# A change to a kernel

A Trainium2 kernel in Tile for eight cores. Each change is traced through the code before it is run; then its result is given, and at the end why.

## The inputs

From the reference program:

~~~python
kernel_name = 'mk_xattn_ffn_d1_seqx_r4_ec5ece'
~~~

The reference program's inputs, by name, type and shape, before any split over the cores:

~~~text
x: bfloat16 [8, 512, 256]
ctx_1024: bfloat16 [8, 1601, 256]
L0_xattn_Wq: bfloat16 [256, 256]
L0_xattn_bq: bfloat16 [256]
L0_xattn_Wk: bfloat16 [256, 256]
L0_xattn_bk: bfloat16 [256]
L0_xattn_Wv: bfloat16 [256, 256]
L0_xattn_bv: bfloat16 [256]
L0_xattn_Wo: bfloat16 [256, 256]
L0_xattn_bo: bfloat16 [256]
L0_ffn_w_gate: bfloat16 [704, 256]
L0_ffn_w_up: bfloat16 [704, 256]
L0_ffn_w_down: bfloat16 [256, 704]
~~~

## The kernel

This version passes the check below.

~~~python
from contextlib import ExitStack
import concourse.bass as bass
from concourse import mybir
from concourse.masks import make_identity
F32 = mybir.dt.float32
BF = mybir.dt.bfloat16
I32 = mybir.dt.int32
ALU = mybir.AluOpType
ACTF = mybir.ActivationFunctionType
AX = mybir.AxisListType
ALL = ("core_a", "core_b", "hbm")
B, S, D, SK, H, HD, FI = 8, 512, 256, 1601, 16, 16, 704
NT = 13
HORD = (0, 2, 4, 6, 1, 3, 5, 7)
GROUPS = [list(range(8))]
BIG = float(2**22)
SHRINK = 1.0 + 2.0**-20
def input_shard_spec():
    return {
        "x": (ALL, None, None),
        "ctx_1024": (ALL, None, None),
        "L0_ffn_w_gate": (ALL, None),
        "L0_ffn_w_up": (ALL, None),
        "L0_ffn_w_down": (ALL, None),
    }
def kernel(tc, ins, outs):
    nc = tc.nc
    with tc.sbuf_pool(name="const", bufs=1) as cp, tc.sbuf_pool(
        name="work", bufs=3
    ) as wp, tc.sbuf_pool(name="single", bufs=1) as lp, tc.sbuf_pool(name="pt", bufs=5) as ptp, tc.psum_pool(
        name="psA", bufs=1
    ) as psA, tc.tile_pool(
        name="dr", bufs=1, space=bass.MemoryType.DRAM
    ) as dp:
        _kernel(tc, nc, ins, outs, cp, lp, wp, ptp, psA, dp)
def _kernel(tc, nc, ins, outs, cp, lp, wp, ptp, psA, dp):
    x_d, ctx_d, out_d = ins["x"], ins["ctx_1024"], outs[0]
    ET = mybir.EngineType
    every = {ET.PE, ET.Activation, ET.DVE, ET.Pool}
    es = ExitStack()
    es.enter_context(tc.manual_schedule(engines=every))
    V, A, G, T = nc.vector, nc.scalar, nc.gpsimd, nc.tensor
    xs = cp.tile([128, 4, D], BF, name="xs")
    xsrc = x_d[0].rearrange("(t p) d -> p t d", p=128)
    wnat = {k: cp.tile([128, 2, D], BF, name="n" + k) for k in ("Wq", "Wk", "Wv", "Wo")}
    cx = cp.tile([128, 12, D], BF, name="cx")
    cxl = cp.tile([65, D], BF, name="cxl")
    csrc = ctx_d[0, 0:1536].rearrange("(p t) d -> p t d", t=12)
    bcol = cp.tile([128, 4, 2], BF, name="bcol")
    bo_b = cp.tile([128, D], BF, name="bo_b")
    wsh = cp.tile([128, 3, 11, 16], BF, name="wsh")
    def wload(eng, k):
        eng.dma_start(out=wnat[k][:], in_=ins["L0_xattn_" + k][:, :].rearrange("(b p) d -> p b d", p=128))
    def bload(i, k):
        nc.sync.dma_start(
            out=bcol[:, i], in_=ins["L0_xattn_" + k][:].rearrange("(b p) -> p b", p=128), allow_slow_non_contiguous=True
        )
    nc.sync.dma_start(out=xs[:, 0:2], in_=xsrc[:, 0:2])
    wload(A, "Wk")
    nc.sync.dma_start(out=cx[:, 0:4], in_=csrc[:, 0:4])
    wload(nc.sync, "Wq")
    bload(0, "bq")
    bload(1, "bk")
    wload(nc.sync, "Wv")
    nc.sync.dma_start(out=cx[:, 4:8], in_=csrc[:, 4:8])
    nc.sync.dma_start(out=cx[:, 8:12], in_=csrc[:, 8:12])
    nc.sync.dma_start(out=cxl[:], in_=ctx_d[0, 1536:1601])
    nc.sync.dma_start(out=xs[:, 2:4], in_=xsrc[:, 2:4])
    for i, k in enumerate(("w_gate", "w_up", "w_down")):
        nc.sync.dma_start(
            out=wsh[:, i], in_=ins["L0_ffn_" + k][:, :].flatten().rearrange("(p n c) -> p n c", p=128, c=16)
        )
    wload(nc.sync, "Wo")
    bload(2, "bv")
    nc.sync.dma_start(out=bo_b[:], in_=ins["L0_xattn_bo"][:].unsqueeze(0).to_broadcast([128, D]))
    warm = cp.tile([128, 1], F32, name="warm")
    mhalf = cp.tile([128, 4], F32, name="mhalf")
    G.memset(mhalf[:], -0.5)
    pows = cp.tile([128, 2], F32, name="pows")
    G.memset(pows[:, 0:1], -0.5)
    G.memset(pows[:, 1:2], 0.5)
    A.activation(out=warm[:], in_=mhalf[:, 0:1], func=ACTF.Exp)
    ident = cp.tile([128, 128], BF, name="ident")
    make_identity(nc, ident[:])
    pi = cp.tile([128, 1], I32, name="pi")
    G.iota(pi[:], pattern=[[0, 1]], base=0, channel_multiplier=1)
    vaug = cp.tile([128, NT, H, HD + 1], BF, name="vaug")
    V.tensor_scalar(out=pi[:], in0=pi[:], scalar1=16, scalar2=4, op0=ALU.bitwise_and, op1=ALU.logical_shift_right)
    msk = cp.tile([128, 2], F32, name="msk")
    V.tensor_copy(out=msk[:, 1:2], in_=pi[:])
    V.tensor_scalar(out=msk[:, 0:1], in0=msk[:, 1:2], scalar1=-1.0, scalar2=1.0, op0=ALU.mult, op1=ALU.add)
    bcf = cp.tile([128, 2, 2], F32, name="bcf")
    bqm = cp.tile([128, 2, 2], F32, name="bqm")
    def rstd(mv, n):
        ve = wp.tile([128, 2], F32, name="ve", tag="ve")
        r = wp.tile([128, 2], F32, name="rs", tag="rs")
        G.tensor_scalar(out=ve[:, :n], in0=mv[:, :n, 1], scalar1=1e-5, scalar2=1.0, op0=ALU.add, op1=ALU.mult)
        G.tensor_tensor(out=r[:, :n], in0=ve[:, :n], in1=mhalf[:, :n], op=ALU.pow)
        return r
    xn = cp.tile([128, 4, D], BF, name="xn")
    def ln1(t0):
        st = wp.tile([128, 2, 6], F32, name="st", tag="st")
        mv = wp.tile([128, 2, 2], F32, name="mv", tag="mv")
        for t in range(2):
            V.bn_stats(out=st[:, t], in_=xs[:, t0 + t])
        for t in range(2):
            V.bn_aggr(out=mv[:, t], in_=st[:, t])
        r1 = rstd(mv, 2)
        yield
        for t in range(2):
            V.tensor_scalar(
                out=xn[:, t0 + t], in0=xs[:, t0 + t], scalar1=mv[:, t, 0:1], scalar2=r1[:, t : t + 1], op0=ALU.subtract, op1=ALU.mult
            )
    def act_copy(out, in_):
        A.activation(out=out, in_=in_, func=ACTF.Copy)
    def dve_copy(out, in_):
        V.tensor_copy(out=out, in_=in_)
    wT = {k: cp.tile([128, 2, D], BF, name="T" + k) for k in wnat}
    xnT = cp.tile([128, 2, S], BF, name="xnT")
    qz = cp.tile([128, 2, 2, S], BF, name="qz")
    cT = cp.tile([128, 2, SK], BF, name="cT")
    kT = cp.tile([128, 2, SK], BF, name="kT")
    mstack = ExitStack()
    mpool = None
    def m_tile(shape, dt, name):
        return mpool.tile(shape, dt, name=name, tag="m")
    def wtrans(k, pt, copy):
        ps = pt([128, 2, 256], BF, "wtp")
        for ki in range(2):
            for ob in range(2):
                T.transpose(out=ps[:, ki, ob * 128 : ob * 128 + 128], in_=wnat[k][:, ob, ki * 128 : ki * 128 + 128], identity=ident[:])
        copy(wT[k][:], ps[:])
    def xtrans(t0, pt, copy):
        ps = pt([128, 2, 256], BF, "xtp")
        for ki in range(2):
            for t in range(2):
                T.transpose(out=ps[:, ki, t * 128 : t * 128 + 128], in_=xn[:, t0 + t, ki * 128 : ki * 128 + 128], identity=ident[:])
        copy(xnT[:, :, t0 * 128 : t0 * 128 + 256], ps[:])
    def qproj(b, q0, pt, split):
        ps = pt([128, 256], F32, "qps")
        for ki in range(2):
            T.matmul(ps[:], lhsT=wT["Wq"][:, ki, b * 128 : b * 128 + 128], rhs=xnT[:, ki, q0 : q0 + 256], start=ki == 0, stop=ki == 1)
        V.tensor_scalar(out=qz[:, b, 0, q0 : q0 + 256], in0=ps[:], scalar1=bcf[:, 0, b : b + 1], scalar2=msk[:, 0:1], op0=ALU.add, op1=ALU.mult)
        if split:
            A.activation(out=qz[:, b, 1, q0 : q0 + 256], in_=ps[:], func=ACTF.Identity, scale=msk[:, 1:2], bias=bqm[:, b, 1:2])
        else:
            V.tensor_scalar(out=qz[:, b, 1, q0 : q0 + 256], in0=ps[:], scalar1=bcf[:, 0, b : b + 1], scalar2=msk[:, 1:2], op0=ALU.add, op1=ALU.mult)
    def ctrans(t0, pt, copies):
        nj, m = (2, 128) if t0 < 12 else (1, 65)
        n = (nj - 1) * 128 + m
        ps = pt([128, 2, 256], BF, "ctp")
        for ki in range(2):
            for j in range(nj):
                src = cx[:, t0 + j] if t0 < 12 else cxl[:]
                T.transpose(out=ps[:, ki, j * 128 : j * 128 + m], in_=src[:, ki * 128 : ki * 128 + 128], identity=ident[:m, :m])
        o = t0 * 128
        if len(copies) == 1:
            copies[0](cT[:, :, o : o + n], ps[:, :, :n])
        else:
            for ki in range(2):
                copies[ki](cT[:, ki, o : o + n], ps[:, ki, :n])
    def kproj(t0, b, pt, act):
        n = 256 if t0 < 12 else 65
        o = t0 * 128
        ps = pt([128, 256], F32, "kps")
        for ki in range(2):
            T.matmul(ps[:, :n], lhsT=wT["Wk"][:, ki, b * 128 : b * 128 + 128], rhs=cT[:, ki, o : o + n], start=ki == 0, stop=ki == 1)
        if act:
            A.activation(out=kT[:, b, o : o + n], in_=ps[:, :n], func=ACTF.Identity, bias=bcf[:, 1, b : b + 1])
        else:
            V.tensor_scalar(out=kT[:, b, o : o + n], in0=ps[:, :n], scalar1=bcf[:, 1, b : b + 1], scalar2=None, op0=ALU.add)
    def vproj(t0, b, pt, copy):
        nj, m = (2, 128) if t0 < 12 else (1, 65)
        ps = pt([128, 2, 8, HD], F32, "vps")
        for j in range(nj):
            kk = (t0 + j) * 128
            for ki in range(2):
                T.matmul(
                    ps[:m, j], lhsT=cT[:, ki, kk : kk + m], rhs=wT["Wv"][:, ki, b * 128 : b * 128 + 128], start=ki == 0 and j == 0, stop=ki == 1, skip_group_check=True
                )
        copy(vaug[:m, t0 : t0 + nj, b * 8 : b * 8 + 8, :HD], ps[:m, :nj])
    with tc.psum_pool(name="psP", bufs=6) as psP:
        def p_tile(shape, dt, name):
            return psP.tile(shape, dt, name=name, tag="p")
        ln = ln1(0)
        next(ln)
        G.memset(vaug[:, :, :, HD : HD + 1], 1.0)
        wtrans("Wk", p_tile, act_copy)
        ctrans(0, p_tile, (act_copy,))
        ctrans(2, p_tile, (dve_copy,))
        wtrans("Wq", p_tile, act_copy)
        for _ in ln:
            pass
        V.tensor_copy(out=bcf[:], in_=bcol[:, 0:2])
        V.tensor_tensor(out=bqm[:], in0=bcf[:, 0].unsqueeze(2).to_broadcast([128, 2, 2]), in1=msk[:].unsqueeze(1).to_broadcast([128, 2, 2]), op=ALU.mult)
        kproj(0, 0, p_tile, True)
        kproj(2, 0, p_tile, True)
        xtrans(0, p_tile, dve_copy)
        qproj(0, 0, p_tile, True)
        wtrans("Wv", p_tile, dve_copy)
    def quant_steps(src, dst, nb, floor, tag, wp=wp):
        P = 128
        am = wp.tile([P, nb], F32, name="am", tag="am" + tag)
        sc = wp.tile([P, nb], F32, name="sc", tag="sc" + tag)
        rs = wp.tile([P, nb], F32, name="rq", tag="rq" + tag)
        t = wp.tile([P, nb, 16], F32, name="qt", tag="qt" + tag)
        M = wp.tile([P, nb, 16], F32, name="qM", tag="qM" + tag)
        V.tensor_reduce(out=am[:], in_=src, axis=AX.X, op=ALU.max, apply_absolute_value=True)
        V.tensor_scalar(out=sc[:], in0=am[:], scalar1=1.0 / 6.0, scalar2=floor, op0=ALU.mult, op1=ALU.max)
        V.tensor_scalar(out=rs[:], in0=sc[:], scalar1=SHRINK, scalar2=None, op0=ALU.mult)
        yield
        V.reciprocal(out=rs[:], in_=rs[:])
        V.tensor_tensor(out=t[:], in0=src, in1=rs[:].unsqueeze(2).to_broadcast([P, nb, 16]), op=ALU.mult)
        yield
        V.tensor_scalar(out=M[:].bitcast(I32), in0=t[:].bitcast(I32), scalar1=0x7FFFFFFF, scalar2=None, op0=ALU.bitwise_and)
        V.tensor_scalar(out=M[:], in0=M[:], scalar1=1.0, scalar2=BIG, op0=ALU.max, op1=ALU.mult)
        G.tensor_tensor(out=t[:], in0=t[:], in1=M[:], op=ALU.add)
        G.tensor_tensor(out=t[:], in0=t[:], in1=M[:], op=ALU.subtract)
        G.tensor_tensor(out=dst, in0=t[:], in1=sc[:].unsqueeze(2).to_broadcast([P, nb, 16]), op=ALU.mult)
    def quant(*args):
        for _ in quant_steps(*args):
            pass
    gT = cp.tile([128, 2, 2, FI], BF, name="gT")
    dT = cp.tile([128, 6, D], BF, name="dT")
    gn = [cp.tile([128, 6, D], BF, name="gn%d" % k) for k in range(2)]
    dn = cp.tile([128, 2, FI], BF, name="dn")
    wq_s = cp.tile([128, 528], BF, name="wq_s")
    def weights_gather():
        wall = cp.tile([128, 8, 528], BF, name="wall")
        with tc.collective(replica_groups=GROUPS, shared_outs=[wall[:]], sems=1) as cc:
            inc = cc.remote_dma_broadcast_einops(wall[:], wq_s[:], remote_sem=cc.sems[0], repeat="R p f -> S p R f")
            cc.wait_inc(cc.sems[0], inc, acquire=[wall[:]])
        wd = dp.tile([3, 8, 128, 176], BF, name="wd")
        for k in range(3):
            nc.sync.dma_start(out=wd[k].rearrange("r p f -> p r f"), in_=wall[:, :, k * 176 : k * 176 + 176])
        wfl = wd[:].rearrange("k r p f -> k (r p f)")
        for k in range(2):
            gsrc = wfl[k].rearrange("(o d) -> o d", d=D)
            nc.sync.dma_start(out=gn[k][:, 0:5], in_=gsrc[0:640].rearrange("(t p) d -> p t d", p=128))
            nc.sync.dma_start(out=gn[k][0:64, 5], in_=gsrc[640:704])
        nc.sync.dma_start(out=dn[:], in_=wfl[2].rearrange("(b p i) -> p b i", b=2, p=128))
    def gtrans(k, ki, hh):
        ps = m_tile([128, 384], BF, "gtp")
        n = 384 if hh == 0 else 320
        for t in range(3):
            m = min(128, n - t * 128)
            T.transpose(out=ps[:, t * 128 : t * 128 + m], in_=gn[k][:m, 3 * hh + t, ki * 128 : ki * 128 + 128], identity=ident[:m, :m])
        V.tensor_copy(out=gT[:, ki, k, 384 * hh : 384 * hh + n], in_=ps[:, :n])
    def dtrans(hh):
        ps = m_tile([128, 2, D], BF, "dtp")
        for j in range(2):
            t = 2 * hh + j
            m = 128 if t < 5 else 64
            for b in range(2):
                T.transpose(out=ps[:m, j, b * 128 : b * 128 + 128], in_=dn[:, b, t * 128 : t * 128 + m], identity=ident[:])
        if hh < 2:
            V.tensor_copy(out=dT[:, 2 * hh : 2 * hh + 2], in_=ps[:])
        else:
            V.tensor_copy(out=dT[:, 4], in_=ps[:, 0])
            V.tensor_copy(out=dT[:64, 5], in_=ps[:64, 1])
    crow = cp.tile([128, D], F32, name="crow_sb")
    xr = cp.tile([128, 4, D], F32, name="xr")
    def const_row():
        ps = m_tile([128, D], F32, "crow")
        for ki in range(2):
            T.matmul(ps[:], lhsT=bcol[:, 2, ki : ki + 1].to_broadcast([128, 128]), rhs=wT["Wo"][:, ki], start=ki == 0, stop=ki == 1)
        V.tensor_tensor(out=crow[:], in0=ps[:], in1=bo_b[:], op=ALU.add)
        for t in range(4):
            G.tensor_tensor(out=xr[:, t], in0=xs[:, t], in1=crow[:], op=ALU.add)
    def rest():
        mt, dc = m_tile, dve_copy
        wqs = quant_steps(wsh[:].rearrange("p k n c -> p (k n) c"), wq_s[:].rearrange("p (n c) -> p n c", c=16), 33, 1e-12, "w", lp)
        ln = ln1(2)
        stages = [
            lambda: vproj(0, 0, mt, dc),
            lambda: vproj(2, 0, mt, dc),
            lambda: ctrans(4, mt, (dc,)),
            lambda: ctrans(6, mt, (dc,)),
            lambda: kproj(4, 0, mt, False),
            lambda: (kproj(6, 0, mt, False), next(wqs)),
            lambda: (vproj(4, 0, mt, dc), next(wqs)),
            lambda: (vproj(6, 0, mt, dc), next(wqs, None)),
            lambda: (ctrans(8, mt, (dc,)), weights_gather()),
            lambda: ctrans(10, mt, (dc,)),
            lambda: kproj(8, 0, mt, False),
            lambda: kproj(10, 0, mt, False),
            lambda: vproj(8, 0, mt, dc),
            lambda: vproj(10, 0, mt, dc),
            lambda: (ctrans(12, mt, (dc,)), next(ln)),
            lambda: kproj(12, 0, mt, False),
            lambda: (vproj(12, 0, mt, dc), next(ln, None)),
            lambda: qproj(1, 0, mt, False),
            lambda: kproj(0, 1, mt, False),
            lambda: kproj(2, 1, mt, False),
            lambda: vproj(0, 1, mt, dc),
            lambda: vproj(2, 1, mt, dc),
            lambda: kproj(4, 1, mt, False),
            lambda: kproj(6, 1, mt, False),
            lambda: vproj(4, 1, mt, dc),
            lambda: vproj(6, 1, mt, dc),
            lambda: kproj(8, 1, mt, False),
            lambda: kproj(10, 1, mt, False),
            lambda: vproj(8, 1, mt, dc),
            lambda: vproj(10, 1, mt, dc),
            lambda: (kproj(12, 1, mt, False), vproj(12, 1, mt, dc)),
            lambda: xtrans(2, mt, dc),
            lambda: qproj(0, 256, mt, False),
            lambda: qproj(1, 256, mt, False),
            lambda: wtrans("Wo", mt, dc),
            lambda: const_row(),
        ]
        stages += [(lambda k=k, ki=ki, hh=hh: gtrans(k, ki, hh)) for k in range(2) for ki in range(2) for hh in range(2)]
        stages += [(lambda hh=hh: dtrans(hh)) for hh in range(3)]
        for f in stages:
            f()
            yield 0
    def gather(qt, y):
        ev = cp.tile([128, 8, D], BF, name="every%d" % qt)
        with tc.collective(replica_groups=GROUPS, shared_outs=[ev[:]], sems=1) as cc:
            inc = cc.remote_dma_broadcast_einops(ev[:], y[:], remote_sem=cc.sems[0], repeat="R p f -> S p R f")
            cc.wait_inc(cc.sems[0], inc, acquire=[ev[:]])
        nc.sync.dma_start(out=out_d[:, qt * 128 : qt * 128 + 128, :].rearrange("r p d -> p r d"), in_=ev[:])
    def ffn(qt, O, lag=5):
        def transp(src, o, n):
            ps = m_tile([128, n, 128], BF, "ftp")
            w = src.shape[1] - 128 * (n - 1)
            for i in range(n):
                m = 128 if i < n - 1 else w
                T.transpose(out=ps[:m, i], in_=src[:, i * 128 : i * 128 + m], identity=ident[:])
            if w == 128:
                V.tensor_copy(out=o, in_=ps[:])
            else:
                V.tensor_copy(out=o[:, : n - 1], in_=ps[:, : n - 1])
                V.tensor_copy(out=o[:w, n - 1], in_=ps[:w, n - 1])
        oT = wp.tile([128, 2, 128], BF, name="oT", tag="oT")
        transp(O, oT[:], 2)
        yield 0
        ps = m_tile([128, D], F32, "aps")
        for ki in range(2):
            T.matmul(ps[:], lhsT=oT[:, ki], rhs=wT["Wo"][:, ki], start=ki == 0, stop=ki == 1)
        x2 = wp.tile([128, D], F32, name="x2", tag="x2")
        V.tensor_tensor(out=x2[:], in0=ps[:], in1=xr[:, qt], op=ALU.add)
        st = wp.tile([128, 6], F32, name="st2", tag="st2")
        mv = wp.tile([128, 1, 2], F32, name="mv2", tag="mv2")
        V.bn_stats(out=st[:], in_=x2[:])
        V.bn_aggr(out=mv[:, 0], in_=st[:])
        r = rstd(mv, 1)
        xm = wp.tile([128, 16, 16], F32, name="xm", tag="xm")
        V.tensor_scalar(out=xm[:].rearrange("p a b -> p (a b)"), in0=x2[:], scalar1=mv[:, 0, 0:1], scalar2=r[:, 0:1], op0=ALU.subtract, op1=ALU.mult)
        xq = wp.tile([128, D], BF, name="xq", tag="xq")
        quant(xm[:], xq[:].rearrange("p (a b) -> p a b", b=16), 16, 1e-12, "x")
        yield 4
        xT = wp.tile([128, 2, 128], BF, name="xT", tag="xT")
        transp(xq, xT[:], 2)
        yield 0
        hq = wp.tile([128, FI], BF, name="hq", tag="hq")
        cw = FI // 4
        for o in (0, 2 * cw):
            g_s = wp.tile([128, 2 * cw], F32, name="g_s", tag="g_s")
            a_s = wp.tile([128, 2 * cw], F32, name="a_s", tag="a_s")
            for c in (0, cw):
                ps = m_tile([128, 2, 256], F32, "gu")
                for k in range(2):
                    for ki in range(2):
                        T.matmul(ps[:, k, :cw], lhsT=xT[:, ki], rhs=gT[:, ki, k, o + c : o + c + cw], start=ki == 0 and k == 0, stop=ki == 1, skip_group_check=True)
                V.tensor_copy(out=g_s[:, c : c + cw], in_=ps[:, 0, :cw])
                V.tensor_tensor(out=a_s[:, c : c + cw], in0=g_s[:, c : c + cw], in1=ps[:, 1, :cw], op=ALU.mult)
                if o == 0 or c == 0:
                    yield 0
            h2 = wp.tile([128, 22, 16], F32, name="h2", tag="h2")
            A.activation(out=g_s[:], in_=g_s[:], func=ACTF.Tanh, scale=0.5)
            V.scalar_tensor_tensor(out=h2[:].rearrange("p a b -> p (a b)"), in0=g_s[:], scalar=1.0, in1=a_s[:], op0=ALU.add, op1=ALU.mult)
            quant(h2[:], hq[:, o : o + 2 * cw].rearrange("p (a b) -> p a b", b=16), 22, 2e-12, "h")
        yield lag
        hT = wp.tile([128, 6, 128], BF, name="hT", tag="hT")
        transp(hq[:, 0:384], hT[:, 0:3], 3)
        yield 0
        transp(hq[:, 384:704], hT[:, 3:6], 3)
        yield 0
        ps = m_tile([128, D], F32, "dps")
        for t in range(6):
            m = 128 if t < 5 else 64
            T.matmul(ps[:], lhsT=hT[:m, t], rhs=dT[:m, t], start=t == 0, stop=t == 5)
            if t == 2 and qt == 2:
                yield 0
        y = wp.tile([128, D], BF, name="y", tag="y")
        V.scalar_tensor_tensor(out=y[:], in0=ps[:], scalar=0.5, in1=x2[:], op0=ALU.mult, op1=ALU.add)
        gather(qt, y)
    def make_groups():
        out = []
        for ci, (q0, n) in enumerate(((0, 256), (256, 128), (384, 128))):
            per = 512 // n
            for b in range(2):
                banks = []
                for c in range(3):
                    for hs in (HORD[:4], HORD[4:]):
                        for t0 in range(4 * c, 4 * c + 4, per):
                            for h in hs:
                                banks.append([(h, t0 + j, j * n) for j in range(per)])
                gs = [(banks[i : i + 3], 128, 512) for i in range(0, len(banks), 3)]
                tl = [[(2 * k, 12, 0), (2 * k + 1, 12, n)] for k in range(4)]
                gs += [(tl[0:2], 65, 2 * n), (tl[2:4], 65, 2 * n)]
                for i, g in enumerate(gs):
                    out.append((ci, q0, n, b, i == 0, i == len(gs) - 1) + g)
        return out
    pools = ExitStack()
    psS = pools.enter_context(tc.psum_pool(name="psS", bufs=2))
    mpool = mstack.enter_context(tc.psum_pool(name="psM", bufs=1))
    groups = make_groups()
    pts = {}
    Os = {}
    acc = None
    def emit_qk(i):
        ci, q0, n, b, first, last, banks, rows, w = groups[i]
        sp = psS.tile([128, 3, 512], F32, name="S", tag="S")
        pt = ptp.tile([128, 3, 512], BF, name="P", tag="P")
        for bi, bank in enumerate(banks):
            for h, t, col in bank:
                r = 32 * (h // 2)
                T.matmul(
                    sp[:rows, bi, col : col + n],
                    lhsT=kT[r : r + 32, b, t * 128 : t * 128 + rows],
                    rhs=qz[r : r + 32, b, h % 2, q0 : q0 + n],
                    start=True,
                    stop=True,
                    tile_position=(r, 0),
                    skip_group_check=True,
                )
        nb = len(banks)
        A.activation(out=pt[:rows, :nb, :w], in_=sp[:rows, :nb, :w], func=ACTF.Exp, scale=0.25)
        pts[i] = pt
    def emit_av(i):
        nonlocal acc
        ci, q0, n, b, first, last, banks, rows, w = groups[i]
        nq = n // 128
        pt = pts.pop(i)
        if first:
            acc = psA.tile([128, nq, 8, HD + 1], F32, name="acc", tag="acc")
        st = first
        for bi, bank in enumerate(banks):
            for h, t, col in bank:
                for q in range(nq):
                    T.matmul(
                        acc[:, q, h],
                        lhsT=pt[:rows, bi, col + q * 128 : col + q * 128 + 128],
                        rhs=vaug[:rows, t, b * 8 + h],
                        start=st,
                        stop=t == 12,
                        skip_group_check=True,
                    )
                    st = False
        if last:
            if b == 0:
                Os[ci] = wp.tile([128, nq, D], BF, name="O", tag="O%d" % ci)
            rec = wp.tile([128, nq, 8], F32, name="rec", tag="rec%d" % nq)
            V.reciprocal(out=rec[:], in_=acc[:, :, :, HD])
            V.tensor_tensor(
                out=Os[ci][:, :, b * 128 : b * 128 + 128].rearrange("p q (h d) -> p q h d", d=HD),
                in0=acc[:, :, :, :HD],
                in1=rec[:].unsqueeze(3).to_broadcast([128, nq, 8, HD]),
                op=ALU.mult,
            )
            return b == 1
        return False
    def ffn_tail(qt, O):
        def bank(tag, shape=(128, 2, 256)):
            return psT.tile(list(shape), F32, name="t" + tag, tag=tag)
        A.activation(out=warm[:], in_=O[:, 128:129], func=ACTF.Silu)
        def transp(src, dst, tag, w):
            ps = bank(tag, (128, 2, 128))
            for i in range(2):
                wi = min(128, w - 128 * i)
                T.matmul(ps[:wi, i], lhsT=src[:, i * 128 : i * 128 + wi], rhs=ident[:], start=i == 0, stop=True, skip_group_check=True)
            return ps
        oT = lp.tile([128, 2, 128], BF, name="oTl")
        ps = transp(O, oT, "a", 256)
        V.tensor_copy(out=oT[:], in_=ps[:])
        ps = bank("b", (128, D))
        for ki in range(2):
            T.matmul(ps[:], lhsT=oT[:, ki], rhs=wT["Wo"][:, ki], start=ki == 0, stop=ki == 1)
        x2 = lp.tile([128, D], F32, name="x2l")
        V.tensor_tensor(out=x2[:], in0=ps[:], in1=xr[:, qt], op=ALU.add)
        st = lp.tile([128, 6], F32, name="stl")
        mv = lp.tile([128, 2], F32, name="mvl")
        V.bn_stats(out=st[:], in_=x2[:])
        V.bn_aggr(out=mv[:], in_=st[:])
        xc = lp.tile([128, 16, 16], F32, name="xc")
        V.tensor_scalar(out=xc[:].rearrange("p a b -> p (a b)"), in0=x2[:], scalar1=mv[:, 0:1], scalar2=None, op0=ALU.subtract)
        ve = lp.tile([128, 1], F32, name="vel")
        r = lp.tile([128, 2], F32, name="rl")
        G.tensor_scalar(out=ve[:], in0=mv[:, 1:2], scalar1=1e-5, scalar2=SHRINK * SHRINK, op0=ALU.add, op1=ALU.mult)
        G.tensor_tensor(out=r[:], in0=ve[:].to_broadcast([128, 2]), in1=pows[:], op=ALU.pow)
        def quant2(src, dst, nb, tag, late, r):
            am = lp.tile([128, nb], F32, name="am" + tag)
            sc = lp.tile([128, nb], F32, name="sc" + tag)
            rs = lp.tile([128, nb], F32, name="rq" + tag)
            t = lp.tile([128, nb, 16], F32, name="qt" + tag)
            M = lp.tile([128, nb, 16], F32, name="qM" + tag)
            full = [128, nb, 16]
            V.tensor_reduce(out=am[:], in_=src, axis=AX.X, op=ALU.max, apply_absolute_value=True)
            if r is None:
                V.tensor_scalar(out=sc[:], in0=am[:], scalar1=-1.0 / 6.0, scalar2=-1e-12, op0=ALU.mult, op1=ALU.min)
                V.tensor_scalar(out=rs[:], in0=sc[:], scalar1=-SHRINK, scalar2=None, op0=ALU.mult)
            else:
                V.tensor_scalar(out=am[:], in0=am[:], scalar1=-SHRINK / 6.0, scalar2=None, op0=ALU.mult)
                V.tensor_scalar(out=sc[:], in0=am[:], scalar1=r[:, 0:1], scalar2=-1e-12, op0=ALU.mult, op1=ALU.min)
                V.tensor_scalar(out=rs[:], in0=sc[:], scalar1=r[:, 1:2], scalar2=-1.0, op0=ALU.mult, op1=ALU.mult)
            V.reciprocal(out=rs[:], in_=rs[:])
            E = V if late else G
            E.tensor_tensor(out=t[:], in0=src, in1=rs[:].unsqueeze(2).to_broadcast(full), op=ALU.mult)
            A.activation(out=M[:], in_=t[:], func=ACTF.Abs, scale=BIG)
            yield
            V.scalar_tensor_tensor(out=t[:], in0=M[:], scalar=BIG, in1=t[:], op0=ALU.max, op1=ALU.add)
            V.scalar_tensor_tensor(out=t[:], in0=M[:], scalar=BIG, in1=t[:], op0=ALU.max, op1=ALU.subtract)
            E.tensor_tensor(out=dst, in0=t[:], in1=sc[:].unsqueeze(2).to_broadcast(full), op=ALU.mult)
        xq = lp.tile([128, D], BF, name="xql")
        for _ in quant2(xc[:], xq[:].rearrange("p (a b) -> p a b", b=16), 16, "xl", True, r):
            pass
        yield
        xT = lp.tile([128, 2, 128], BF, name="xTl")
        ps = transp(xq, xT, "a", 256)
        V.tensor_copy(out=xT[:], in_=ps[:])
        cws = (256, 256, 192)
        hs, hqs = [], []
        for c in range(3):
            o, cw = c * 256, cws[c]
            gu = bank("g%d" % c)
            for k in range(2):
                for ki in range(2):
                    T.matmul(gu[:, k, :cw], lhsT=xT[:, ki], rhs=gT[:, ki, k, o : o + cw], start=ki == 0 and k == 0, stop=ki == 1, skip_group_check=True)
            s = lp.tile([128, cw], F32, name="sl%d" % c)
            A.activation(out=s[:], in_=gu[:, 0, :cw], func=ACTF.Silu)
            h = lp.tile([128, cw // 16, 16], F32, name="hl%d" % c)
            V.tensor_tensor(out=h[:].rearrange("p a b -> p (a b)"), in0=s[:], in1=gu[:, 1, :cw], op=ALU.mult)
            hs.append(h)
            hqs.append(lp.tile([128, cw], BF, name="hql%d" % c))
        yield
        def hidden(c):
            g = quant2(hs[c][:], hqs[c][:].rearrange("p (a b) -> p a b", b=16), cws[c] // 16, "hl%d" % c, c == 2, None)
            next(g)
            return g
        dps = bank("d", (128, D))
        def down(c):
            hT = lp.tile([128, 2, 128], BF, name="hTl%d" % c)
            ps = transp(hqs[c], hT, "bab"[c], cws[c])
            if c < 2:
                act_copy(hT[:], ps[:])
            else:
                act_copy(hT[:, 0], ps[:, 0])
                V.tensor_copy(out=hT[:64, 1], in_=ps[:64, 1])
            for j in range(2):
                m = 128 if c < 2 or j == 0 else 64
                T.matmul(dps[:], lhsT=hT[:m, j], rhs=dT[:m, 2 * c + j], start=c == 0 and j == 0, stop=c == 2 and j == 1)
        g0 = hidden(0)
        g1 = hidden(1)
        for _ in g0:
            pass
        g2 = hidden(2)
        for _ in g1:
            pass
        down(0)
        for _ in g2:
            pass
        down(1)
        down(2)
        y = lp.tile([128, D], BF, name="yl")
        V.tensor_tensor(out=y[:], in0=dps[:], in1=x2[:], op=ALU.add)
        gather(qt, y)
    side = []
    def add_side(prio, gen, at):
        side.append([prio, at, gen])
        side.sort(key=lambda e: e[0])
    def run_side(i):
        for e in side:
            if e[1] <= i:
                try:
                    e[1] = i + 1 + next(e[2])
                    return True
                except StopIteration:
                    side.remove(e)
                    return run_side(i)
        return False
    add_side(1, rest(), -3)
    emit_qk(0)
    emit_qk(1)
    for i in range(-3, 0):
        run_side(i)
    queue = [0, 1]
    for i in range(2, len(groups) + 2):
        if i == 37:
            es.close()
            es.enter_context(tc.manual_schedule(engines={ET.PE, ET.Activation}))
        if i < len(groups):
            emit_qk(i)
            queue.append(i)
        short = i < len(groups) and groups[i][8] < 512
        busy = i < len(groups) - 1 and not (short and groups[i][5])
        if busy:
            run_side(i)
        k = 1 if len(queue) <= 3 else 2
        if queue and groups[queue[0]][4] and queue[0] > 0 and len(queue) == 3 and i < len(groups):
            k = 0
        for _ in range(k):
            if queue:
                j = queue.pop(0)
                if emit_av(j):
                    ci = groups[j][0]
                    if ci == 0:
                        add_side(2, ffn(0, Os[0][:, 0]), i + 1)
                        add_side(3, ffn(1, Os[0][:, 1]), i + 1)
                    elif ci == 1:
                        add_side(0, ffn(2, Os[1][:, 0], 4), i + 1)
        if busy and not short and i > 37 and i % 2:
            run_side(i)
    while queue:
        emit_av(queue.pop(0))
    es.close()
    mstack.close()
    pools.close()
    with ExitStack() as es:
        mpool = es.enter_context(tc.psum_pool(name="psM2", bufs=1))
        psT = es.enter_context(tc.psum_pool(name="psT", bufs=1))
        es.enter_context(tc.manual_schedule(engines={ET.PE, ET.Activation, ET.Pool}))
        for _ in ffn_tail(3, Os[2][:, 0]):
            while side:
                i += 1
                run_side(i)
~~~

## The check

Each version is built for the chip and then run in the instruction-level simulator with its race detector on. The run must end, and the outputs must be finite and agree with the reference within bounds. A version can fail by a data race, a semaphore race, a deadlock, NaN or inf, wrong values, a read of memory that it has not written, or a refusal by the build. The simulator fills memory that was never written with NaN and refuses most reads of bytes that still belong to an earlier tile. Tile gives a tile its slot at its first write; tiles of one tag take their slots in the order in which the code first writes them, while other ready work may be reordered; a deadlock over slots is found when the kernel is built.

## Change 1, to the kernel above

~~~diff
--- before.py
+++ after.py
@@ -1,5 +1,4 @@
 from contextlib import ExitStack
-import concourse.bass as bass
 from concourse import mybir
 from concourse.masks import make_identity
 F32 = mybir.dt.float32
@@ -29,11 +28,9 @@
         name="work", bufs=3
     ) as wp, tc.sbuf_pool(name="single", bufs=1) as lp, tc.sbuf_pool(name="pt", bufs=5) as ptp, tc.psum_pool(
         name="psA", bufs=1
-    ) as psA, tc.tile_pool(
-        name="dr", bufs=1, space=bass.MemoryType.DRAM
-    ) as dp:
-        _kernel(tc, nc, ins, outs, cp, lp, wp, ptp, psA, dp)
-def _kernel(tc, nc, ins, outs, cp, lp, wp, ptp, psA, dp):
+    ) as psA:
+        _kernel(tc, nc, ins, outs, cp, lp, wp, ptp, psA)
+def _kernel(tc, nc, ins, outs, cp, lp, wp, ptp, psA):
     x_d, ctx_d, out_d = ins["x"], ins["ctx_1024"], outs[0]
     ET = mybir.EngineType
     every = {ET.PE, ET.Activation, ET.DVE, ET.Pool}
@@ -48,7 +45,8 @@
     csrc = ctx_d[0, 0:1536].rearrange("(p t) d -> p t d", t=12)
     bcol = cp.tile([128, 4, 2], BF, name="bcol")
     bo_b = cp.tile([128, D], BF, name="bo_b")
-    wsh = cp.tile([128, 3, 11, 16], BF, name="wsh")
+    wsh = cp.tile([88, 54, 16], BF, name="wsh")
+    wshf = wsh[:].rearrange("p n c -> p (n c)")
     def wload(eng, k):
         eng.dma_start(out=wnat[k][:], in_=ins["L0_xattn_" + k][:, :].rearrange("(b p) d -> p b d", p=128))
     def bload(i, k):
@@ -66,10 +64,10 @@
     nc.sync.dma_start(out=cx[:, 8:12], in_=csrc[:, 8:12])
     nc.sync.dma_start(out=cxl[:], in_=ctx_d[0, 1536:1601])
     nc.sync.dma_start(out=xs[:, 2:4], in_=xsrc[:, 2:4])
-    for i, k in enumerate(("w_gate", "w_up", "w_down")):
-        nc.sync.dma_start(
-            out=wsh[:, i], in_=ins["L0_ffn_" + k][:, :].flatten().rearrange("(p n c) -> p n c", p=128, c=16)
-        )
+    for i, k in enumerate(("w_gate", "w_up")):
+        nc.sync.dma_start(out=wshf[:, i * 256 : i * 256 + 256], in_=ins["L0_ffn_" + k][:, :])
+    for i in range(2):
+        nc.sync.dma_start(out=wshf[32 * i : 32 * i + 32, 512:864], in_=ins["L0_ffn_w_down"][:, 352 * i : 352 * i + 352])
     wload(nc.sync, "Wo")
     bload(2, "bv")
     nc.sync.dma_start(out=bo_b[:], in_=ins["L0_xattn_bo"][:].unsqueeze(0).to_broadcast([128, D]))
@@ -77,6 +75,7 @@
     mhalf = cp.tile([128, 4], F32, name="mhalf")
     G.memset(mhalf[:], -0.5)
     pows = cp.tile([128, 2], F32, name="pows")
+    G.memset(wsh[64:88, 32:54], 0.0)
     G.memset(pows[:, 0:1], -0.5)
     G.memset(pows[:, 1:2], 0.5)
     A.activation(out=warm[:], in_=mhalf[:, 0:1], func=ACTF.Exp)
@@ -185,6 +184,8 @@
         ln = ln1(0)
         next(ln)
         G.memset(vaug[:, :, :, HD : HD + 1], 1.0)
+        wtr = cp.tile([128, 544], BF, name="wtr")
+        G.memset(wtr[96:128, 480:544], 0.0)
         wtrans("Wk", p_tile, act_copy)
         ctrans(0, p_tile, (act_copy,))
         ctrans(2, p_tile, (dve_copy,))
@@ -198,8 +199,7 @@
         xtrans(0, p_tile, dve_copy)
         qproj(0, 0, p_tile, True)
         wtrans("Wv", p_tile, dve_copy)
-    def quant_steps(src, dst, nb, floor, tag, wp=wp):
-        P = 128
+    def quant_steps(src, dst, nb, floor, tag, wp=wp, P=128):
         am = wp.tile([P, nb], F32, name="am", tag="am" + tag)
         sc = wp.tile([P, nb], F32, name="sc", tag="sc" + tag)
         rs = wp.tile([P, nb], F32, name="rq", tag="rq" + tag)
@@ -220,44 +220,36 @@
     def quant(*args):
         for _ in quant_steps(*args):
             pass
-    gT = cp.tile([128, 2, 2, FI], BF, name="gT")
-    dT = cp.tile([128, 6, D], BF, name="dT")
-    gn = [cp.tile([128, 6, D], BF, name="gn%d" % k) for k in range(2)]
-    dn = cp.tile([128, 2, FI], BF, name="dn")
-    wq_s = cp.tile([128, 528], BF, name="wq_s")
+    wq_s = cp.tile([88, 54, 16], BF, name="wq_s")
+    wall = cp.tile([128, 8, 544], BF, name="wall")
+    KD = (128, 128, 96)
     def weights_gather():
-        wall = cp.tile([128, 8, 528], BF, name="wall")
+        wqf = wq_s[:].rearrange("p n c -> p (n c)")
+        ps = m_tile([128, 544], BF, "wsp")
+        for j in range(4):
+            T.transpose(out=ps[:, j * 88 : j * 88 + 88], in_=wqf[:88, j * 128 : j * 128 + 128], identity=ident[:88, :88])
+        for j, w in enumerate(KD):
+            T.transpose(out=ps[:w, 352 + j * 64 : 416 + j * 64], in_=wqf[:64, 512 + j * 128 : 512 + j * 128 + w], identity=ident[:64, :64])
+        V.tensor_copy(out=wtr[:, 0:480], in_=ps[:, 0:480])
+        V.tensor_copy(out=wtr[:96, 480:544], in_=ps[:96, 480:544])
         with tc.collective(replica_groups=GROUPS, shared_outs=[wall[:]], sems=1) as cc:
-            inc = cc.remote_dma_broadcast_einops(wall[:], wq_s[:], remote_sem=cc.sems[0], repeat="R p f -> S p R f")
+            inc = cc.remote_dma_broadcast_einops(wall[:], wtr[:], remote_sem=cc.sems[0], repeat="R p f -> S p R f")
             cc.wait_inc(cc.sems[0], inc, acquire=[wall[:]])
-        wd = dp.tile([3, 8, 128, 176], BF, name="wd")
-        for k in range(3):
-            nc.sync.dma_start(out=wd[k].rearrange("r p f -> p r f"), in_=wall[:, :, k * 176 : k * 176 + 176])
-        wfl = wd[:].rearrange("k r p f -> k (r p f)")
+    def gate_up(ps, xT, c):
         for k in range(2):
-            gsrc = wfl[k].rearrange("(o d) -> o d", d=D)
-            nc.sync.dma_start(out=gn[k][:, 0:5], in_=gsrc[0:640].rearrange("(t p) d -> p t d", p=128))
-            nc.sync.dma_start(out=gn[k][0:64, 5], in_=gsrc[640:704])
-        nc.sync.dma_start(out=dn[:], in_=wfl[2].rearrange("(b p i) -> p b i", b=2, p=128))
-    def gtrans(k, ki, hh):
-        ps = m_tile([128, 384], BF, "gtp")
-        n = 384 if hh == 0 else 320
-        for t in range(3):
-            m = min(128, n - t * 128)
-            T.transpose(out=ps[:, t * 128 : t * 128 + m], in_=gn[k][:m, 3 * hh + t, ki * 128 : ki * 128 + 128], identity=ident[:m, :m])
-        V.tensor_copy(out=gT[:, ki, k, 384 * hh : 384 * hh + n], in_=ps[:, :n])
-    def dtrans(hh):
-        ps = m_tile([128, 2, D], BF, "dtp")
-        for j in range(2):
-            t = 2 * hh + j
-            m = 128 if t < 5 else 64
-            for b in range(2):
-                T.transpose(out=ps[:m, j, b * 128 : b * 128 + 128], in_=dn[:, b, t * 128 : t * 128 + m], identity=ident[:])
-        if hh < 2:
-            V.tensor_copy(out=dT[:, 2 * hh : 2 * hh + 2], in_=ps[:])
-        else:
-            V.tensor_copy(out=dT[:, 4], in_=ps[:, 0])
-            V.tensor_copy(out=dT[:64, 5], in_=ps[:64, 1])
+            for ki in range(2):
+                o = (2 * k + ki) * 88
+                T.matmul(
+                    ps[:, k, :176].rearrange("p (r j) -> p r j", j=88), lhsT=xT[:, ki], rhs=wall[:, 2 * c : 2 * c + 2, o : o + 88],
+                    start=ki == 0 and k == 0, stop=ki == 1, skip_group_check=True,
+                )
+    def down_proj(ps, hT, hf):
+        for j, m in enumerate(KD):
+            o = 352 + j * 64 + hf * 32
+            T.matmul(
+                ps.rearrange("p (r j) -> p r j", j=32), lhsT=hT[:m, j], rhs=wall[:m, :, o : o + 32],
+                start=hf == 0 and j == 0, stop=hf == 1 and j == 2, skip_group_check=True,
+            )
     crow = cp.tile([128, D], F32, name="crow_sb")
     xr = cp.tile([128, 4, D], F32, name="xr")
     def const_row():
@@ -269,7 +261,7 @@
             G.tensor_tensor(out=xr[:, t], in0=xs[:, t], in1=crow[:], op=ALU.add)
     def rest():
         mt, dc = m_tile, dve_copy
-        wqs = quant_steps(wsh[:].rearrange("p k n c -> p (k n) c"), wq_s[:].rearrange("p (n c) -> p n c", c=16), 33, 1e-12, "w", lp)
+        wqs = quant_steps(wsh[:], wq_s[:], 54, 1e-12, "w", lp, 88)
         ln = ln1(2)
         stages = [
             lambda: vproj(0, 0, mt, dc),
@@ -280,7 +272,7 @@
             lambda: (kproj(6, 0, mt, False), next(wqs)),
             lambda: (vproj(4, 0, mt, dc), next(wqs)),
             lambda: (vproj(6, 0, mt, dc), next(wqs, None)),
-            lambda: (ctrans(8, mt, (dc,)), weights_gather()),
+            lambda: ctrans(8, mt, (dc,)),
             lambda: ctrans(10, mt, (dc,)),
             lambda: kproj(8, 0, mt, False),
             lambda: kproj(10, 0, mt, False),
@@ -293,6 +285,7 @@
             lambda: kproj(0, 1, mt, False),
             lambda: kproj(2, 1, mt, False),
             lambda: vproj(0, 1, mt, dc),
+            lambda: weights_gather(),
             lambda: vproj(2, 1, mt, dc),
             lambda: kproj(4, 1, mt, False),
             lambda: kproj(6, 1, mt, False),
@@ -309,8 +302,6 @@
             lambda: wtrans("Wo", mt, dc),
             lambda: const_row(),
         ]
-        stages += [(lambda k=k, ki=ki, hh=hh: gtrans(k, ki, hh)) for k in range(2) for ki in range(2) for hh in range(2)]
-        stages += [(lambda hh=hh: dtrans(hh)) for hh in range(3)]
         for f in stages:
             f()
             yield 0
@@ -355,34 +346,28 @@
         yield 0
         hq = wp.tile([128, FI], BF, name="hq", tag="hq")
         cw = FI // 4
-        for o in (0, 2 * cw):
+        for hf in range(2):
             g_s = wp.tile([128, 2 * cw], F32, name="g_s", tag="g_s")
             a_s = wp.tile([128, 2 * cw], F32, name="a_s", tag="a_s")
-            for c in (0, cw):
+            for j in range(2):
+                c = j * cw
                 ps = m_tile([128, 2, 256], F32, "gu")
-                for k in range(2):
-                    for ki in range(2):
-                        T.matmul(ps[:, k, :cw], lhsT=xT[:, ki], rhs=gT[:, ki, k, o + c : o + c + cw], start=ki == 0 and k == 0, stop=ki == 1, skip_group_check=True)
+                gate_up(ps, xT, 2 * hf + j)
                 V.tensor_copy(out=g_s[:, c : c + cw], in_=ps[:, 0, :cw])
                 V.tensor_tensor(out=a_s[:, c : c + cw], in0=g_s[:, c : c + cw], in1=ps[:, 1, :cw], op=ALU.mult)
-                if o == 0 or c == 0:
-                    yield 0
+                yield 0
             h2 = wp.tile([128, 22, 16], F32, name="h2", tag="h2")
             A.activation(out=g_s[:], in_=g_s[:], func=ACTF.Tanh, scale=0.5)
             V.scalar_tensor_tensor(out=h2[:].rearrange("p a b -> p (a b)"), in0=g_s[:], scalar=1.0, in1=a_s[:], op0=ALU.add, op1=ALU.mult)
-            quant(h2[:], hq[:, o : o + 2 * cw].rearrange("p (a b) -> p a b", b=16), 22, 2e-12, "h")
-        yield lag
-        hT = wp.tile([128, 6, 128], BF, name="hT", tag="hT")
-        transp(hq[:, 0:384], hT[:, 0:3], 3)
-        yield 0
-        transp(hq[:, 384:704], hT[:, 3:6], 3)
-        yield 0
+            quant(h2[:], hq[:, hf * 352 : hf * 352 + 352].rearrange("p (a b) -> p a b", b=16), 22, 2e-12, "h")
+        yield -lag
+        hT = wp.tile([128, 2, 3, 128], BF, name="hT", tag="hT")
+        for hf in range(2):
+            transp(hq[:, hf * 352 : hf * 352 + 352], hT[:, hf], 3)
+            yield 0
         ps = m_tile([128, D], F32, "dps")
-        for t in range(6):
-            m = 128 if t < 5 else 64
-            T.matmul(ps[:], lhsT=hT[:m, t], rhs=dT[:m, t], start=t == 0, stop=t == 5)
-            if t == 2 and qt == 2:
-                yield 0
+        for hf in range(2):
+            down_proj(ps[:], hT[:, hf], hf)
         y = wp.tile([128, D], BF, name="y", tag="y")
         V.scalar_tensor_tensor(out=y[:], in0=ps[:], scalar=0.5, in1=x2[:], op0=ALU.mult, op1=ALU.add)
         gather(qt, y)
@@ -506,63 +491,50 @@
                 V.tensor_scalar(out=sc[:], in0=am[:], scalar1=r[:, 0:1], scalar2=-1e-12, op0=ALU.mult, op1=ALU.min)
                 V.tensor_scalar(out=rs[:], in0=sc[:], scalar1=r[:, 1:2], scalar2=-1.0, op0=ALU.mult, op1=ALU.mult)
             V.reciprocal(out=rs[:], in_=rs[:])
-            E = V if late else G
-            E.tensor_tensor(out=t[:], in0=src, in1=rs[:].unsqueeze(2).to_broadcast(full), op=ALU.mult)
+            (V if late[0] else G).tensor_tensor(out=t[:], in0=src, in1=rs[:].unsqueeze(2).to_broadcast(full), op=ALU.mult)
             A.activation(out=M[:], in_=t[:], func=ACTF.Abs, scale=BIG)
             yield
             V.scalar_tensor_tensor(out=t[:], in0=M[:], scalar=BIG, in1=t[:], op0=ALU.max, op1=ALU.add)
             V.scalar_tensor_tensor(out=t[:], in0=M[:], scalar=BIG, in1=t[:], op0=ALU.max, op1=ALU.subtract)
-            E.tensor_tensor(out=dst, in0=t[:], in1=sc[:].unsqueeze(2).to_broadcast(full), op=ALU.mult)
+            (V if late[1] else G).tensor_tensor(out=dst, in0=t[:], in1=sc[:].unsqueeze(2).to_broadcast(full), op=ALU.mult)
         xq = lp.tile([128, D], BF, name="xql")
-        for _ in quant2(xc[:], xq[:].rearrange("p (a b) -> p a b", b=16), 16, "xl", True, r):
+        for _ in quant2(xc[:], xq[:].rearrange("p (a b) -> p a b", b=16), 16, "xl", (True, True), r):
             pass
         yield
         xT = lp.tile([128, 2, 128], BF, name="xTl")
         ps = transp(xq, xT, "a", 256)
         V.tensor_copy(out=xT[:], in_=ps[:])
-        cws = (256, 256, 192)
         hs, hqs = [], []
-        for c in range(3):
-            o, cw = c * 256, cws[c]
-            gu = bank("g%d" % c)
-            for k in range(2):
-                for ki in range(2):
-                    T.matmul(gu[:, k, :cw], lhsT=xT[:, ki], rhs=gT[:, ki, k, o : o + cw], start=ki == 0 and k == 0, stop=ki == 1, skip_group_check=True)
-            s = lp.tile([128, cw], F32, name="sl%d" % c)
-            A.activation(out=s[:], in_=gu[:, 0, :cw], func=ACTF.Silu)
-            h = lp.tile([128, cw // 16, 16], F32, name="hl%d" % c)
-            V.tensor_tensor(out=h[:].rearrange("p a b -> p (a b)"), in0=s[:], in1=gu[:, 1, :cw], op=ALU.mult)
+        for hf in range(2):
+            h = lp.tile([128, 22, 16], F32, name="hl%d" % hf)
+            hff = h[:].rearrange("p a b -> p (a b)")
+            for j in range(2):
+                gu = bank(("g0", "g1", "g2", "b")[2 * hf + j])
+                gate_up(gu, xT, 2 * hf + j)
+                s = lp.tile([128, 176], F32, name="sl%d%d" % (hf, j))
+                A.activation(out=s[:], in_=gu[:, 0, :176], func=ACTF.Silu)
+                V.tensor_tensor(out=hff[:, 176 * j : 176 * j + 176], in0=s[:], in1=gu[:, 1, :176], op=ALU.mult)
             hs.append(h)
-            hqs.append(lp.tile([128, cw], BF, name="hql%d" % c))
+            hqs.append(lp.tile([128, 352], BF, name="hql%d" % hf))
         yield
-        def hidden(c):
-            g = quant2(hs[c][:], hqs[c][:].rearrange("p (a b) -> p a b", b=16), cws[c] // 16, "hl%d" % c, c == 2, None)
-            next(g)
-            return g
         dps = bank("d", (128, D))
-        def down(c):
-            hT = lp.tile([128, 2, 128], BF, name="hTl%d" % c)
-            ps = transp(hqs[c], hT, "bab"[c], cws[c])
-            if c < 2:
-                act_copy(hT[:], ps[:])
-            else:
-                act_copy(hT[:, 0], ps[:, 0])
-                V.tensor_copy(out=hT[:64, 1], in_=ps[:64, 1])
-            for j in range(2):
-                m = 128 if c < 2 or j == 0 else 64
-                T.matmul(dps[:], lhsT=hT[:m, j], rhs=dT[:m, 2 * c + j], start=c == 0 and j == 0, stop=c == 2 and j == 1)
-        g0 = hidden(0)
-        g1 = hidden(1)
-        for _ in g0:
-            pass
-        g2 = hidden(2)
-        for _ in g1:
-            pass
-        down(0)
-        for _ in g2:
-            pass
-        down(1)
-        down(2)
+        hTs = [lp.tile([128, 3, 128], BF, name="hTl%d" % c) for c in range(2)]
+        def turn(c):
+            ps = bank(("g0", "a")[c], (128, 3, 128))
+            for j, m in enumerate(KD):
+                T.matmul(ps[:m, j], lhsT=hqs[c][:, j * 128 : j * 128 + m], rhs=ident[:], start=j == 0, stop=True, skip_group_check=True)
+            act_copy(hTs[c][:, 0:2], ps[:, 0:2])
+            V.tensor_copy(out=hTs[c][:96, 2], in_=ps[:96, 2])
+        gs = [quant2(hs[c][:], hqs[c][:].rearrange("p (a b) -> p a b", b=16), 22, "hl%d" % c, (True, False) if c == 0 else (True, True), None) for c in range(2)]
+        next(gs[0])
+        next(gs[1])
+        for g in gs:
+            for _ in g:
+                pass
+        for c in range(2):
+            turn(c)
+        for c in range(2):
+            down_proj(dps[:], hTs[c], c)
         y = lp.tile([128, D], BF, name="yl")
         V.tensor_tensor(out=y[:], in0=dps[:], in1=x2[:], op=ALU.add)
         gather(qt, y)
@@ -574,8 +546,10 @@
         for e in side:
             if e[1] <= i:
                 try:
-                    e[1] = i + 1 + next(e[2])
-                    return True
+                    n = next(e[2])
+                    e[1] = i + 1 + max(n, -n - 1)
+                    if n >= 0:
+                        return True
                 except StopIteration:
                     side.remove(e)
                     return run_side(i)
@@ -606,12 +580,10 @@
                 if emit_av(j):
                     ci = groups[j][0]
                     if ci == 0:
-                        add_side(2, ffn(0, Os[0][:, 0]), i + 1)
+                        add_side(0.5, ffn(0, Os[0][:, 0]), i + 1)
                         add_side(3, ffn(1, Os[0][:, 1]), i + 1)
                     elif ci == 1:
                         add_side(0, ffn(2, Os[1][:, 0], 4), i + 1)
-        if busy and not short and i > 37 and i % 2:
-            run_side(i)
     while queue:
         emit_av(queue.pop(0))
     es.close()
@@ -620,8 +592,11 @@
     with ExitStack() as es:
         mpool = es.enter_context(tc.psum_pool(name="psM2", bufs=1))
         psT = es.enter_context(tc.psum_pool(name="psT", bufs=1))
-        es.enter_context(tc.manual_schedule(engines={ET.PE, ET.Activation, ET.Pool}))
-        for _ in ffn_tail(3, Os[2][:, 0]):
-            while side:
-                i += 1
-                run_side(i)
+        es.enter_context(tc.manual_schedule(engines={ET.PE, ET.Activation}))
+        tail = ffn_tail(3, Os[2][:, 0])
+        next(tail)
+        while side:
+            i += 1
+            run_side(i)
+        for _ in tail:
+            pass
~~~

### Trace

1. Hunks in order.
- Import and `dr` DRAM pool removed.
- `wsh` becomes [88,54,16] with view `wshf`; four loads replace three; a Pool memset is added on `wsh[64:88, 32:54]`.
- `wtr` [128,544] is added, with a memset on `wtr[96:128, 480:544]`.
- `quant_steps` gains `P`.
- `gT`, `dT`, `gn`, `dn`, `gtrans`, `dtrans` go; `wall` becomes [128,8,544]; `gate_up` and `down_proj` read it directly.
- `weights_gather` moves to its own stage and transposes before sending.
- `ffn` uses halves of 352 and yields `-lag`; `run_side` handles negatives; the `ffn(0)` priority becomes 0.5; the second `run_side` call per trip goes.
- Tail: two halves, bank tags reused, Pool no longer manual.

2. Is every byte of `wsh` written before `src=wsh[:]`? Old reshapes give shards of 88x256 for gate and up, 32x704 for down. Gate fills columns 0:256, up 256:512, both on 88 partitions. Down halves fill columns 512:864 on partitions 0:32 and 32:64. The memset covers blocks 32:54, columns 512:864, on 64:88. Total 54*16 = 864. Blocks of 16 stay inside a row, and 352 = 22*16, so the quantization groups are unchanged. Zero rows get the scale `1e-12`, so the reciprocal is finite. All written.

3. Transposes in `weights_gather`: four [88,128] blocks go to `ps[:, 0:352]`. Then `wqf[:64, 512+128j : ...+w]` with w = 128, 128, 96 ends at column 864 and fills 352:416, 416:480, 480:544. The tile takes 1088 bytes, one bank. The Trainium skill's PSUM page warns that 2-byte transposes write pairs as words: counts 88 and 64 are even and starts 2*88j and 2*(352+64j) are multiples of 4, so each element lands in place.

4. Does the send read unwritten `wtr`? Copies cover 0:480 on all partitions and 480:544 on :96; the Pool memset covers 96:128. Nothing reads `ps[96:128, 480:544]`. Closed by `G.memset(wtr[96:128, 480:544], 0.0)`.

5. Values in `gate_up`: offset `(2 * k + ki) * 88` picks gate ki 0,1 at 0, 88 and up at 176, 264. Ranks 2c, 2c+1 give hidden units 176c to 176c+175. First c=0: ranks 0,1; last c=3: ranks 6,7, units 528:704. Output `ps[:, k, :176]` stays inside one 2 KiB bank, and only the first matmul has `start`; k=1 finds clear bits and overwrites, then adds.

6. Values in `down_proj`: `o = 352 + j*64 + hf*32`. The transposed row index is 32*hf + r, so the column holds output row 32*rank+r and hidden 352*hf+128j+p. Output is 8*32 = 256 columns. `hT[:m, j]` uses m = 96 for j=2, matching 352 = 128+128+96; the unwritten part of `hT` above 96 is not read. One group, six matmuls, start only at the first.

7. Does anything read `wall` before it is sent, now that the priority of `ffn(0)` is above `rest`? `rest` has 37 stages: three at -3..-1, then stage s at trip s-2, so `const_row` is at i=35. ci 0 owns groups 0..35; `emit_av(35)` comes at i=37 and `ffn(0)` starts at 38. `weights_gather` ran at i=20. So `wall`, `xr` and `Wo` are written earlier in the code, and `acquire=[wall[:]]` makes the wait the producer that the matmuls depend on.

8. Does the inserted stage push later projections behind their readers? Stage 23, `vproj(2, 1)`, moves to i=21. At i=20 `queue[0]` is 18 with length 3, so k=0; at i=21 k=2 emits av 18 and 19. Group 19 needs t=2,3, and `run_side(21)` precedes the av calls: written in time. `kproj(4, 1)` is at 22, first read by group 23. `kproj(6, 1)` is at 23, first read at bank 20, group 24. `vproj(4, 1)` is at 24 and av(23) at 25. `vproj(6, 1)` is at 25 and av(24) at 26. `kproj(8, 1)` is at 26 for group 28; the t=12 pair is at 30 for group 34. `qproj(0, 256)` is at 32 and `qproj(1, 256)` at 33, for groups 36 and 46. All hold.

9. `run_side` with `-lag`: n=-5 gives delay max(-5,4)=4 and goes on to the next entry; n=0 gives 0 and returns. Removal is followed by a return, so iteration is safe. Can the drain loop spin for ever? `i += 1` passes every wait and each generator ends.

10. Slots: are `m` tiles held over a yield in `ffn`? Each `transp`, `gu` and `dps` tile is read out before the next yield; the old mid-`dps` yield is gone. `g_s` and `a_s` cross yields, one per generator. ffn0 does its gate steps at about i=46..50, ffn1 at 51..54 and 60, ffn2 from 66. With `bufs=3` no writer waits for a tile whose last reader comes after it. `x2`, `hq`, `hT` need one each for three generators.

11. PSUM at the tail: psA 1, psM2 1, psT tags a, b, g0, g1, g2, d: eight banks. `b` first holds the Wo product, read into `x2` before the fourth `gu`. `turn(0)` reuses g0 after Silu and the multiply; `turn(1)` reuses a after `xT`. PE order turn 0, turn 1, down 0, down 1 and ACT order Silu x4, Abs x2, copies form no cycle. ACT and DVE both read a `gu` or `turn` bank; Tile serializes same-bank accesses of two engines.

12. Tail arithmetic: negative `sc` and `rs` are kept, so the two negations cancel. The final product of half 0 is on Pool, with SBUF operands only. In `turn`, starts at j=0 only; j=1,2 use fresh columns. `hTs[c][:96, 2]` is what `down_proj` reads.

13. Pool unmanaged at the tail: could the last two gathers misorder? Each has its own `cc.sems[0]` and `ev`, and its source `y` is a tracked tile; the same program runs on all cores. The Trainium skill does not say how the collective allocates semaphores, so some risk stays.

14. Leftovers and legality: no use of `bass`, `dp`, `gT`, `dT`, `gn` or `dn` remains. Memsets start at partitions 64 and 96. SBUF shrinks: roughly 17 KiB of weight tiles go, a few KiB come. VectorE multiplies take one PSUM input each.

15. Weighing: no certain fault was found. The riskiest new access is PE reading `wall` straight from the collective, closed by `cc.wait_inc(cc.sems[0], inc, acquire=[wall[:]])`; next is `vproj(2, 1)` at i=21, just ahead of av(19). Forecast: the version should pass.

Verdict before the run: it passes the check (chance of passing: 86 in 100).

### Result

The version passed the check.

## Why change 1 passed

A near version read memory that it had not written, or went out of bounds:

~~~text
concourse.bass_interp.WorkerFailure: Worker process crashed during simulation: 3 (exit code 1), 4 (exit code 1), 5 (exit code 1), 6 (exit code 1), 7 (exit code 1)
Worker 3 raised RuntimeError: Attempt to read data for sbuf tensor kT_169 (id: 33) accessed memory that's uninitialized
(The other workers' errors are in this exception's `raised`, and on stderr.)
~~~

From that version to this one:

~~~diff
--- before.py
+++ after.py
@@ -279,5 +279,4 @@
             lambda: vproj(8, 0, mt, dc),
             lambda: vproj(10, 0, mt, dc),
-            lambda: weights_gather(),
             lambda: (ctrans(12, mt, (dc,)), next(ln)),
             lambda: kproj(12, 0, mt, False),
@@ -287,4 +286,5 @@
             lambda: kproj(2, 1, mt, False),
             lambda: vproj(0, 1, mt, dc),
+            lambda: weights_gather(),
             lambda: vproj(2, 1, mt, dc),
             lambda: kproj(4, 1, mt, False),
~~~

The easily broken place is the order of `kproj` stages against `emit_qk(i)`, which runs before `run_side(i)` in each trip. A group's `kT` slice must therefore come from an earlier trip. This rule is read from the code.

`rest` runs one stage per trip, so giving `weights_gather()` its own stage delays every later stage by one. Groups 18 to 35 are the b=1 groups of ci 0. Group 18 needs `kproj(0, 1)`, and group 19, whose banks reach t=2, needs `kproj(2, 1)`. In the passing order these run at trips 17 and 18, one trip ahead and with none to spare.

The near version puts the gather before `ctrans(12, ...)`. Then `kproj(0, 1)` runs at trip 18, after `emit_qk(18)`, and `kproj(2, 1)` at trip 19, after `emit_qk(19)`. The message names an uninitialized read of `kT_169`; group 18's read is the likely one, since the message gives only the tensor.

Here `lambda: weights_gather(),` stands after `vproj(0, 1, mt, dc)` and runs at trip 20. The shifted stages still arrive: `vproj(2, 1)` at 21, before `emit_av(19)` in that same trip, because `run_side(i)` precedes the `emit_av` calls in each trip; `kproj(4, 1)` at 22 for group 23; `kproj(6, 1)` at 23 for group 24.

The trace in hindsight. Step 8 decided it: its trips 21, 22, 23 and its group numbers 19, 23, 24 recount correctly. It did not mention that `kproj(0, 1)` and `kproj(2, 1)` have no trip to spare, which is what the near version broke. Step 15 ranked the `wall` read above this place.

Step 12 is false in "negative `sc` and `rs` are kept". `sc` is negative, but `rs` is positive: `scalar1=-SHRINK` or `scalar2=-1.0` makes it so. The second negation comes from `op1=ALU.subtract`, which gives M minus t. The cancellation it concluded does hold.

The pass settles step 13's doubt for the simulator; a chip run is not run.

To carry over. When a stage is inserted into a one-stage-per-trip side list, recount for each later stage the trip it now runs in against the first trip that reads its output, and note whether the side call comes before or after that reader within the trip.
